# A change to a kernel

A Trainium2 kernel in raw Bass. Each change is traced through the code before it is run; then its result is given, and at the end why.

## The inputs

The reference program's inputs, by name, type and shape:

~~~text
L0_attn_u: float32 [4, 1024, 128]
L0_attn_nu_log: float32 [64]
L0_attn_theta_log: float32 [64]
L0_attn_gamma_log: float32 [64]
L0_attn_B_re: float32 [64, 128]
L0_attn_B_im: float32 [64, 128]
L0_attn_C_re: float32 [128, 64]
L0_attn_C_im: float32 [128, 64]
L0_attn_D: float32 [128, 128]
L0_ffn_ln1_w: float32 [128]
L0_ffn_ln2_w: float32 [128]
L0_ffn_wq: float32 [128, 128]
L0_ffn_wk: float32 [128, 128]
L0_ffn_wv: float32 [128, 128]
L0_ffn_wo: float32 [128, 128]
L0_ffn_gate_w: float32 [8, 128]
L0_ffn_w1: float32 [8, 256, 128]
L0_ffn_w2: float32 [8, 128, 256]
L0_ffn_w3: float32 [8, 256, 128]
~~~

## The kernel

This version passes the check below. Parts that the changes do not touch are left out, as marked.

~~~python
from contextlib import ExitStack
import numpy as np
import concourse.bass as bass
from concourse import mybir
F32 = mybir.dt.float32
BF16 = mybir.dt.bfloat16
I32 = mybir.dt.int32
U32 = mybir.dt.uint32
ALU = mybir.AluOpType
ACT = mybir.ActivationFunctionType
AX_X = mybir.AxisListType.X
P = 128
B, L, H = 4, 1024, 128
NS = 64
NH, HD = 16, 8
NE, INTER = 8, 256
TILES = L // P
HQ = 4
NQ = NH // HQ
QUADS = B * NQ
HALF = 512
# ... lines 22 to 32 left out
CAP_A, CAP_B = EARLY * HALF, 2 * HALF
TILES_A, TILES_B = 56, 24
TILES_T = TILES_A + TILES_B
RW = H + 4
SPARE = 2 * B * L
YR = 8
ROWS_A, ROWS_B = (NE - 1) * CAP_A + TILES_A * P, (NE - 1) * CAP_B + TILES_B * P
BIG = 3.0e38
IC = INTER // P
# ... lines 42 to 56 left out
def build_program(nc, x, nu2, theta2, gamma_row, b_pack, b_swap, c_re_t, c_im_t, d_t, ln1, ln2,
                  wq_t, wk_t, wv_t, wo_t, gate_t, w1_t, w3_t, w2_t, out):
    nc.disable_value_cache = True
    ctx = ExitStack()
    with ctx:
# ... lines 62 to 65 left out
        q_parts = nc.dram_tensor("q_parts", [QUADS * CROSS, HQ * L], BF16).ap()
        k_parts = nc.dram_tensor("k_parts", [QUADS * CROSS, HQ * L], BF16).ap()
        by_token = nc.dram_tensor("by_token", [SPARE + ROWS_A + ROWS_B, H], F32).ap()
        ps = ctx.enter_context(nc.psum_tensor("ps", [P, 8, 512], F32))
        by_expert_rows = nc.dram_tensor("by_expert_rows", [ROWS_A + ROWS_B, RW], F32).ap()
        ws = sb("ws", [P, 4, L])
        wk4 = sb("wk4", [P, 4, L])
        vall = sb("vall", [P, QUADS, TILES, HQ * HD])
        w13 = sb("w13", [P, 2, NE, INTER])
# ... lines 75 to 85 left out
        w2 = sb("w2", [P, NE, IC, H])
# ... lines 87 to 109 left out
        prob = sb("prob", [P, 8, HALF])
        rest = prob[:, 4:8, :].rearrange("p a n -> p (a n)").rearrange("p (w l) -> p w l", w=2)
# ... lines 112 to 142 left out
        h_rows = front[:, 4 * HALF:4 * HALF + 4 * RW].rearrange("p (k c) -> p k c", k=4)
        h_T = front[:, 4 * HALF + 4 * RW:5 * HALF + 4 * RW]
        sorted_rows = vall[:, :, :, :].rearrange("p n t c -> p (n t c)")
        x_nat = sorted_rows[:, 0:12 * RW].rearrange("p (g k c) -> p g k c", g=3, k=4)
        y_nat = wk4[:, :, :].rearrange("p a (b n) -> p (a b) n", n=HALF)
        LAST = 12 * RW
        h_last = sorted_rows[:, LAST:LAST + 4 * RW].rearrange("p (k c) -> p k c", k=4)
        top = sorted_rows[:, LAST + 4 * RW:LAST + 4 * RW + 32].rearrange("p (k e) -> p k e", k=4)
        topi = sorted_rows[:, LAST + 4 * RW + 32:LAST + 4 * RW + 64].bitcast(U32).rearrange("p (k e) -> p k e", k=4)
        topf = sorted_rows[:, LAST + 4 * RW + 64:LAST + 4 * RW + 72].rearrange("p (s k) -> p s k", s=2)
        same = sorted_rows[:, LAST + 4 * RW + 72:LAST + 4 * RW + 84].rearrange("p (g k) -> p g k", g=3)
        dest = sorted_rows[:, LAST + 4 * RW + 96:LAST + 4 * RW + 96 + TILES_T].bitcast(I32).rearrange("p (g k) -> p g k", k=4)
        share = sorted_rows[:, LAST + 4 * RW + 176:LAST + 4 * RW + 176 + TILES_T].rearrange("p (g k) -> p g k", k=4)
        y_two = packs[:, :].rearrange("p (t s h) -> p t s h", t=16, s=2)
        past = front[:, 5 * HALF + 4 * RW:5 * HALF + 4 * RW + TILES_A * NE].rearrange("p (n e) -> p n e", e=NE)
# ... lines 158 to 162 left out
        flat13 = w13[:, :, :, :].rearrange("p j e c -> p (j e c)")
# ... lines 164 to 167 left out
        h_odd = y_nat[:, 6:8, :].rearrange("p a n -> p (a n)")[:, 0:4 * RW].rearrange("p (k c) -> p k c", k=4)
# ... lines 169 to 171 left out
        angle_in, wb_in, w_in, wl_in = sem("angle_in"), sem("wb_in"), sem("w_in"), sem("wl_in")
# ... lines 173 to 199 left out
        q_clear = sem("q_clear")
# ... lines 201 to 206 left out
        zeros, zero_out = sem("zeros"), sem("zero_out")
# ... lines 208 to 227 left out
        def loop(eng, first, end):
            return nc.Fori(first, end, engines=bass.OrderedEngineSet([eng.engine]), hint_back_edge=True)
# ... lines 230 to 254 left out
        FRONT_AT[EARLY] = ((QUADS - 1, 12), (QUADS - 1, 13))
        FRONT_AT[5] = ((12, 14), (13, 0), (13, 8), (13, 10), (13, 14), (13, 14))
        EXTRA = [{} for _ in range(QUADS)]
        def put(q, g, *names):
            EXTRA[q].setdefault(g, []).extend(names)
        for q in range(QUADS):
            put(q, TURN, ("m_own", None))
            if q + 1 < QUADS:
# ... lines 263 to 266 left out
        ITEMS = [UNITS + sum(map(len, EXTRA[q].values())) for q in range(QUADS)]
        def col_pos(v, q):
            return 1 + sum(ITEMS[:q]) + v + sum(len(names) for g, names in EXTRA[q].items() if g < v // HQ)
# ... lines 270 to 275 left out
        ALL_COLS = col_pos(UNITS - 1, QUADS - 1) + 1
        LAST_ROWS = (QUADS - 1) * ROW_ITEMS
# ... lines 278 to 282 left out
        def row_unit(p, opening):
            half, pair, qt, par = p // 16, p % 16 // 8, p % 8 // 2, p % 2
            first = (6 - 2 * (p % 2)) if opening and p < 16 else row_banks(pair_pos(p, opening))
            return half, pair, qt, par, first
        def head_of(v, q):
            return (ONLY_HEADS if q + 1 == QUADS and v >= 4 * HQ else ROW_HEADS)[v % HQ]
        def col_bank(pos):
            return 4 + pos % 3
        X_BANK, FRONT_BANK, UP_BANK, Y_BANK = 0, 1, 2, 6
        def up_bank(j):
            return UP_BANK + (j - J0) % 4 if j >= J0 else 1 + j % 2
        def y_bank(j):
            return Y_BANK + (j - J0 + 1) % 2 if j >= J0 else 3
        FINAL_USER = J0 + 1
        GROUPS_A, GROUPS = TILES_A // 4, TILES_T // 4
        LATE = {J0 + j: item for j, item in {
            1: ("turn_a", 7), 2: ("turn_h", 6), 3: ("project", 7), 4: ("logits", 6), 8: ("ranks", 6),
            11: ("turn_h", 7), 13: ("logits", 7), 17: ("ranks", 7)}.items()}
        LATE_POS = {item: n for n, item in enumerate(LATE.values())}
        scale = float(np.float32(1.0) / np.sqrt(np.float32(HD)))
        @block.sync
        def _(sp):
            for b in range(B):
                sp.dma_start(xacc[:, b * TILES:(b + 1) * TILES, :],
                             x[b].rearrange("(t p) h -> p t h", p=P)).then_inc(x_in[b], 16)
            for dst, src in ((wC[0:NS, 0, :], c_re_t), (wC[NS:P, 0, :], c_im_t),
                             (wC[0:NS, 1, :], c_im_t), (wC[NS:P, 1, :], c_re_t),
                             (wD[:, :], d_t), (ln1c[:, :], ln1), (ln2c[:, :], ln2), (wq[:, :], wq_t), (wk[:, :], wk_t),
# ... lines 311 to 324 stand in the diff
                        sp.wait_ge(ready, b * 2 + w + 1)
                        for j in range(NQ):
                            rows = dram[(b * NQ + j) * CROSS:(b * NQ + j + 1) * CROSS, :]
                            to = rows.rearrange("(o d) (h l) -> (d h) o l", o=PRODUCTS, h=HQ)[:, places[part], :]
                            sp.dma_start(to, parts[32 * j:32 * j + 32, w, part, :].unsqueeze(1)
                                         .to_broadcast([32, PARTS - part, L])).then_inc(parts_out, 16)
            def load_k(n, slot):
                for par in range(2):
                    r = par * ODD + MAX_PARTS
                    sp.dma_start(
                        kpack[r:r + CROSS, slot, :, :],
                        k_parts[bass.ds(n * CROSS, CROSS), :]
                        .rearrange("r (a b l) -> r a b l", b=2, l=L)[:, :, par, :]).then_inc(pack_in[slot], 16)
            def load_q(n, slot, half):
                for par in range(2):
                    r = par * ODD + MAX_PARTS
                    sp.dma_start(
                        qpack[r:r + CROSS, slot, half, :, :],
                        q_parts[bass.ds(n * CROSS, CROSS), :]
                        .rearrange("r (a b l) -> r a b l", b=2, l=L)[:, :, par, half * HALF:(half + 1) * HALF]
                    ).then_inc(pack_in[slot], 16)
            def place_maxima(slot, half):
                for par in range(2):
                    r = par * ODD
                    sp.dma_start(
                        qpack[r:r + MAX_PARTS, slot, half, :, :].rearrange("p a q -> p (a q)"),
                        mtr[16 * par:16 * par + 16, :]).then_inc(m_placed, 16)
            BATCH_PARTS = 16 * 2 * PARTS * NQ
            save_parts(0)
            sp.wait_ge(parts_out, BATCH_PARTS)
            for n in range(2):
                load_k(n, n)
                load_q(n, n, 0)
                load_q(n, n, 1)
            for b in range(1, B):
                save_parts(b)
            sp.wait_ge(col_free, 1)
            place_maxima(0, 0)
            sp.wait_ge(parts_out, B * BATCH_PARTS)
            def sp_quad(q):
                slot = q % 2
                sp.wait_ge(col_free, item_pos("m_own", q) + 1)
                place_maxima(slot, 1)
                if q + 2 < QUADS:
                    sp.wait_ge(col_full, col_pos(JOB - 1, q) + 1)
                    load_q(q + 2, slot, 0)
                sp.wait_ge(col_free, item_pos("m_next", q) + 1)
                place_maxima(1 - slot, 0)
                if q + 2 < QUADS:
                    sp.wait_ge(col_full, col_pos(UNITS - 1, q) + 1)
                    load_k(q + 2, slot)
# ... lines 376 to 381 stand in the diff
                    min_val=0, max_val=ROWS_A + ROWS_B - P,
                    skip_runtime_bounds_check_because="an expert has at most its region's tiles, the last one all of them")[1]
            def load_x(group):
                for k, row in enumerate(rows_of(group)):
                    sp.dma_start(x_nat[:, group % 3, k, :],
                                 by_expert_rows[bass.ds(row, P), :]).then_inc(x_loaded[group % 3], 16)
            def written(groups):
                for r in range(YR):
                    sp.wait_ge(y_out[r], 16 * 4 * len(range(r, groups, YR)))
            def load_y(t):
                if t >= 4:
                    sp.wait_ge(added, t - 3)
                sp.dma_start(y_two[:, t % 4 * 4:t % 4 * 4 + 4, :, :],
                             by_token[t * 2 * HALF:(t + 1) * 2 * HALF, :]
                             .rearrange("(k p s) h -> p k s h", k=4, s=2)).then_inc(y_in[t % 4], 16)
            def store(t):
                sp.wait_ge(added, t + 1)
                sp.dma_start(out[t * HALF:(t + 1) * HALF, :].rearrange("(t p) h -> p t h", p=P),
                             xacc[:, t * 4:t * 4 + 4, :]).then_inc(stored, 16)
            for r in range(2):
                sp.wait_ge(scattered[r], 16 * 4 * EARLY)
            sp.wait_ge(f_tab, 3)
            for group in range(3):
                load_x(group)
            sp.wait_ge(col_free, item_pos("m_own", QUADS - 1) + 1)
            place_maxima((QUADS - 1) % 2, 1)
            for group in range(GROUPS - 3):
                if group + 3 == GROUPS_A:
                    for r in range(2):
                        sp.wait_ge(scattered[r], 16 * 4 * BLOCKS)
                    sp.wait_ge(late_tab, 3)
                sp.wait_ge(x_turned, group + 1)
                sp.wait_ge(dest_ready, group + 1)
                load_x(group + 3)
            written(GROUPS_A)
            for t in range(EARLY):
                load_y(t)
                if t >= 3:
                    store(t - 3)
            for t in range(EARLY - 3, EARLY):
                store(t)
            written(GROUPS)
            for t in range(EARLY, BLOCKS):
                load_y(t)
            for t in range(EARLY, BLOCKS):
                store(t)
# ... lines 428 to 434 stand in the diff
            gp.memset(blank[:, :, 0:H], 0.0).then_inc(zeros, 1)
            gp.memset(blank[:, :, H:H + 1], float(SPARE)).then_inc(zeros, 1)
            gp.memset(blank[:, :, H + 1:RW], -1.0).then_inc(zeros, 1)
            gp.iota(iota8[:, :], pattern=[[1, NE]], base=0, channel_multiplier=0,
                    allow_small_or_imprecise_dtypes=True).then_inc(consts, 1)
            gp.iota(lane[:, :], pattern=[[1, 1]], base=0, channel_multiplier=1,
                    allow_small_or_imprecise_dtypes=True).then_inc(consts, 1)
            gp.iota(token[:, :], pattern=[[2 * P, 4]], base=0, channel_multiplier=2,
                    allow_small_or_imprecise_dtypes=True).then_inc(consts, 1)
            gp.memset(ident[:, :], 0.0).then_inc(consts, 1)
            gp.memset(ones[:, :], 1.0).then_inc(consts, 1)
            gp.memset(power[:, :], -0.5).then_inc(consts, 1)
            gp.iota(iota_t[:, :], pattern=[[1, TILES_A]], base=0, channel_multiplier=0,
                    allow_small_or_imprecise_dtypes=True).then_inc(consts, 1)
            gp.iota(ebase[:, 0, :], pattern=[[CAP_A, NE]], base=0, channel_multiplier=0,
                    allow_small_or_imprecise_dtypes=True).then_inc(consts, 1)
            gp.iota(ebase[:, 1, :], pattern=[[CAP_B, NE]], base=ROWS_A, channel_multiplier=0,
                    allow_small_or_imprecise_dtypes=True).then_inc(consts, 1)
            gp.wait_ge(consts, 9)
            gp.affine_select(out=ident[:, :], in_=ident[:, :], compare_op=ALU.not_equal, fill=1.0,
                             base=0, pattern=[[-1, P]], channel_multiplier=1).then_inc(consts, 1)
            gp.affine_select(out=tri[:, :], in_=ones[:, :], compare_op=ALU.is_gt, fill=0.0,
                             base=0, pattern=[[1, P]], channel_multiplier=-1).then_inc(consts, 1)
            gp.affine_select(out=earlier[:, :].rearrange("p (e f) -> p e f", e=NE),
                             in_=ones[:, 0:NE * NE].rearrange("p (e f) -> p e f", e=NE), compare_op=ALU.is_gt,
                             fill=0.0, base=0, pattern=[[-1, NE], [1, NE]], channel_multiplier=0).then_inc(consts, 1)
            gp.tensor_copy(run[:, 4, :], ebase[:, 0, :]).then_inc(consts, 1)
            def clear_maxima(slot):
                for par in range(2):
                    r = par * ODD
                    gp.memset(qpack[r:r + MAX_PARTS, slot, :, :, :], 0.0).then_inc(q_clear, 1)
# ... lines 466 to 475 left out
            def normalise(dst, src, mean, rstd, n, done, by):
                gp.tensor_tensor(dst, src, mean.to_broadcast([P, TILES, H]), ALU.subtract).then_inc(pool_centred, 1)
                gp.wait_ge(pool_centred, n + 1)
                gp.tensor_tensor(dst, dst, rstd.to_broadcast([P, TILES, H]), ALU.mult).then_inc(done, by)
            def tiles(buf, b):
                return buf[:, bass.ds(b * TILES, TILES), :]
            def keep_z(b, n):
                gp.wait_ge(a_ready, b * TILES + TILES)
                normalise(tiles(zres, b), tiles(xacc, b), mv[:, b % 2, :, 0:1],
                          roots[:, b % 2, 2 * TILES:3 * TILES].unsqueeze(2), n, z_kept, 1)
# ... lines 486 to 498 left out
            def later_roots():
# ... lines 500 to 503 left out
                step(gp.tensor_tensor(y, v, power[:, 0:1].to_broadcast([P, 2 * TILES]), ALU.pow))
# ... lines 505 to 522 left out
            def refill(q):
# ... lines 524 to 527 left out
                clear_maxima(slot)
                gp.wait_ge(q_clear, 2 * q + 6)
# ... lines 530 to 533 left out
            def fold(step, dst, src, part, op):
                step(gp.tensor_tensor(part[:, :, 0:4], src[:, :, 0:4], src[:, :, 4:8], op))
                step(gp.tensor_tensor(part[:, :, 0:2], part[:, :, 0:2], part[:, :, 2:4], op))
                step(gp.tensor_tensor(dst, part[:, :, 0], part[:, :, 1], op))
# ... lines 538 to 550 left out
            def norm_h(t):
# ... lines 552 to 559 left out
                gp.tensor_tensor(rows_for(t)[:, :, 0:H], zres[:, bass.ds(t * 4, 4), :],
                                 rstd.unsqueeze(2).to_broadcast([P, 4, H]), ALU.mult).then_inc(f_norm, 1)
                gp.wait_ge(f_norm, t + 1)
            def pick_two(t):
# ... lines 564 to 568 left out
                for k in range(4):
                    ins = gp.tensor_tensor(above[:, k, :, :], logit[:, k, :].unsqueeze(2).to_broadcast([P, NE, NE]),
                                           logit[:, k, :].unsqueeze(1).to_broadcast([P, NE, NE]), ALU.subtract)
# ... lines 572 to 576 left out
                step(gp.tensor_tensor(by_row(equal), by_row(equal), earlier[:, :].unsqueeze(1)
                                      .to_broadcast([P, 4, NE * NE]), ALU.mult))
# ... lines 579 to 619 left out
            def make_table():
# ... lines 621 to 623 left out
                wide = lambda a: a.unsqueeze(1).to_broadcast([P, n, NE])
# ... lines 625 to 628 left out
                step(gp.tensor_copy(upto, tiles_e))
                step(gp.memset(upto[:, NE - 1:NE], BIG))
                for e in range(1, NE - 1):
                    step(gp.tensor_tensor(upto[:, e:e + 1], upto[:, e - 1:e], tiles_e[:, e:e + 1], ALU.add))
                step(gp.tensor_tensor(past[:, 0:n, :], iota_t[:, 0:n].unsqueeze(2).to_broadcast([P, n, NE]),
                                      wide(upto), ALU.subtract))
                step(gp.tensor_scalar(past[:, 0:n, :], past[:, 0:n, :], 0.0, None, ALU.is_ge))
                step(gp.tensor_tensor(skipped[:, 0:n, :], past[:, 0:n, :], wide(tiles_e), ALU.mult))
                fold(step, expert, past[:, 0:n, :], past[:, 0:n, :], ALU.add)
                fold(step, before, skipped[:, 0:n, :], skipped[:, 0:n, :], ALU.add)
                step(gp.tensor_tensor(offset, iota_t[:, 0:n], before, ALU.subtract))
                step(gp.tensor_scalar(offset, offset, float(P), None, ALU.mult))
                step(gp.tensor_scalar(row, expert, float(CAP_A), None, ALU.mult))
                step(gp.tensor_tensor(row, row, offset, ALU.add))
                gp.tensor_tensor(row_of[:, 0:n], row, lane[:, :].to_broadcast([P, n]), ALU.add).then_inc(f_tab, 1)
                gp.tensor_copy(table[:, 0, 0:n], expert).then_inc(f_tab, 1)
                gp.tensor_copy(table[:, 1, 0:n], row).then_inc(f_tab, 1)
            def sum_early(t):
                gp.wait_ge(col_free, front_pos("project", t) + 1)
                sum_h(t)
                norm_h(t)
            def pick_early(t):
                gp.wait_ge(col_free, front_pos("logits", t) + 1)
                pick_two(t)
                gp.wait_ge(f_gap, t + 1)
            def place_early(t):
# ... lines 655 to 661 stand in the diff
                refill(q)
                pick_early(t)
                place_early(t)
                for n in range(8):
                    gp.wait_ge(col_full, col_pos(min(44 + 3 * n, UNITS - 1), q + 1) + 1)
                    scatter(t, n)
                refill(q + 1)
            sum_early(4)
            pick_early(4)
            refill(12)
            place_early(4)
            sum_early(5)
            for n in range(8):
                scatter(4, n)
            pick_early(5)
            refill(13)
            place_early(5)
            for n in range(8):
                scatter(5, n)
            make_table()
            def scatter_y(j):
                group, k = j // 4, j % 4
                gp.wait_ge(dest_ready, group + 1)
                gp.wait_ge(y_saved, j + 1)
                gp.indirect_dma_start(
                    by_token, bass.IndirectOffsetOnAxis(ap=dest[:, group, k:k + 1], axis=0),
# ... lines 688 to 697 left out
        def _(act):
            for dst, src in ((nu[:, :], nu2), (th[:, :], theta2)):
                act.dma_start(dst, src).then_inc(angle_in, 16)
            for dst, src in ((gam[:, :], gamma_row.to_broadcast([P, P])), (wB[:, 0, :], b_pack), (wB[:, 1, :], b_swap)):
                act.dma_start(dst, src).then_inc(wb_in, 16)
# ... lines 703 to 715 left out
            def normalise(dst, src, t0, negative_mean, rstd, done):
                for t in range(TILES):
                    ins = act.activation(dst(t), src[:, t0 + t, :], ACT.Identity, bias=negative_mean[:, t:t + 1])
# ... lines 719 to 721 left out
                for t in range(TILES):
                    ins = act.activation(dst(t), dst(t), ACT.Copy, scale=rstd[:, t:t + 1])
                ins.then_inc(*done)
            def norm_u(b):
                if b == 2:
                    act.wait_ge(rest_ready, 1)
                some = slice(b * TILES, b * TILES + TILES)
                normalise(lambda t: u_nat[:, t * H:(t + 1) * H], xacc, b * TILES, rx[:, 2, some], rx[:, 1, some],
                          (u_ready, TILES))
# ... lines 731 to 752 left out
                act.wait_ge(z_offset, b + 1)
                for t in range(b * TILES, (b + 1) * TILES):
                    j = t % TILES
                    ins = act.activation(zres[:, t, :], xacc[:, t, :], ACT.Identity, bias=off_za[:, b % 2, 0, j:j + 1],
                                         scale=roots[:, b % 2, 2 * TILES + j:2 * TILES + j + 1])
                ins.then_inc(z_kept, 1)
            def save_v(b, first):
                act.wait_ge(v_done, b + 1)
                for half in range(2):
                    for j in range(NQ):
                        ins = act.activation(
                            vall[:, bass.ds(b * NQ + j, 1), half * 4:half * 4 + 4, :].rearrange("p a t c -> p (a t) c"),
                            ps[:, first + half, :].rearrange("p (t c) -> p t c", t=4)[:, :, 32 * j:32 * j + 32], ACT.Copy)
                ins.then_inc(v_saved, 1)
            def act_batch(b):
                last = b == B - 1
                if b + 2 < B:
                    save_u(b + 2)
                norm_a(b)
                act.wait_ge(a_turned, b + 1)
                act.activation(a_T, bank(0, 2), ACT.Copy, scale=ln1c[:, 0:1]).then_inc(aT_saved, 1)
                if 1 <= b < B - 1:
                    save_v(b - 1, 6)
                if b:
                    act.wait_ge(parts_out, b * (16 * 2 * PARTS * NQ))
                for w in range(2):
# ... lines 779 to 792 stand in the diff
                c = slice(half * HALF, (half + 1) * HALF)
                arcs, sine, cosine = sgn_sin[:, c], x_sin[:, c], bu_back[:, c]
                act.wait_ge(angle_ready, half + 1)
                act.activation(arcs, state_back[:, c], ACT.Abs).then_inc(arc, 1)
                act.activation(sine, state_back[:, c], ACT.Sin, scale=0.5).then_inc(sin_ready, 1)
                act.wait_ge(arc, half + 1)
                act.activation(cosine, arcs, ACT.Sin, scale=-0.5, bias=trig[:, 15:16]).then_inc(sin_ready, 1)
                act.wait_ge(sin_ready, 2 * half + 1)
                act.activation(cos_t[:, c], sine, ACT.Square).then_inc(sines, 1)
                act.wait_ge(sines, half + 1)
                act.activation(cos_t[:, c], cos_t[:, c], ACT.Identity, scale=-2.0, bias=1.0).then_inc(cos_ready, 1)
            def clear_values():
                act.wait_ge(consts, 5)
                act.activation(vpad[:, :, :, :, :].rearrange("p s t h c -> p (s t h c)"),
                               ones[:, 0:1].to_broadcast([P, 2 * TILES * HQ * VW]), ACT.Copy, scale=0.0).then_inc(padded, 1)
                act.wait_ge(padded, 1)
                act.activation(vpad[:, :, :, :, HD:HD + 1].rearrange("p s t h c -> p (s t h) c"),
                               ones[:, 0:2 * TILES * HQ].unsqueeze(2), ACT.Copy).then_inc(padded, 1)
            def clear_maxima(slot):
                for par in range(2):
                    r = par * ODD
                    act.activation(qpack[r:r + MAX_PARTS, slot, :, :, :].rearrange("p f a n -> p (f a n)"),
                                   ones[r:r + MAX_PARTS, 0:1].to_broadcast([MAX_PARTS, 2 * (HQ // 2) * HALF]),
                                   ACT.Copy, scale=0.0).then_inc(q_clear, 1)
            later_squares()
            save_u(0)
# ... lines 819 to 823 left out
            norm_u(1)
            save_u(1)
            norm_u(2)
            for b in range(B):
                act_batch(b)
            def col_copy(name, q, k):
                pos = item_pos(name, q, k)
                act.wait_ge(col_full, pos + 1)
                src = ps[:, col_bank(pos), :]
                if name in ("m_own", "m_next"):
                    ins = act.activation(mtr[:, :], src[0:HQ * 4 * MAX_PARTS, 0:P], ACT.Copy)
                elif name == "turn_a":
                    ins = act.activation(a_T3, src, ACT.Copy)
                elif name == "project":
                    act.wait_ge(h_read, k + 1)
                    ins = act.activation(a_out, src, ACT.Copy)
                elif name == "turn_h":
                    ins = act.activation(h_T, src, ACT.Copy, scale=ln2c[:, 0:1])
                elif name == "logits":
                    ins = act.activation(logit[:, :, :].rearrange("p t e -> p (t e)"), src[:, 0:4 * NE], ACT.Copy)
                else:
                    n = ("prefix", "totals").index(name)
                    ins = act.activation(ranks[:, n, :, :].rearrange("p t e -> p (t e)"), src[:, 0:4 * NE], ACT.Copy)
# ... lines 847 to 853 left out
            def exp_group(g, q):
                for v in range(4 * g, 4 * g + 4):
# ... lines 856 to 858 left out
                    act.activation(prob[:, v % RING, :], bank(col_bank(pos)), ACT.Exp).then_inc(col_free, 1)
# ... lines 860 to 870 left out
            def act_quad(q):
                for g in range(START, 16):
                    exp_group(g, q)
                    if q == QUADS - 1 and g == G0 - 1:
                        save_x(0)
                    if q == QUADS - 1 and g >= G0:
                        j = 2 * (g - G0)
                        gate(j)
                        if j % 4 == 2:
                            save_x(j // 4 + 1)
                        gate(j + 1)
                if q + 1 == QUADS:
                    save_o(UNITS * q, 1)
                    return
                exp_group(0, q + 1)
                save_o(UNITS * q, 1)
                for g in range(1, START):
                    exp_group(g, q + 1)
            def gate(j):
                act.wait_ge(up_done, j + 1)
                if j >= 2:
                    act.wait_ge(hid_done, j - 1)
                if j < J0:
                    ins = act.activation(gact[:, j % 2, :], ps[:, up_bank(j), 0:INTER], ACT.Tanh, scale=0.5)
                else:
                    ins = act.activation(gact[:, j % 2, :], ps[:, up_bank(j), 0:INTER], ACT.Silu)
# ... lines 897 to 903 stand in the diff
            for q in range(QUADS):
                act_quad(q)
            def save_y(j):
                group = j // 4
                act.wait_ge(down_done, j + 1)
                act.wait_ge(dest_ready, group + 1)
                if group >= YR and j % 4 == 0:
                    act.wait_ge(y_out[group % YR], 16 * 4 * (group // YR))
                act.activation(y_nat[:, group % YR, j % 4 * H:(j % 4 + 1) * H],
                               ps[:, y_bank(j), 0:H], ACT.Copy,
                               scale=share[:, group, j % 4:j % 4 + 1]).then_inc(y_saved, 1)
            def late_copy(name, t):
                act.wait_ge(fr_full, LATE_POS[name, t] + 1)
                src = bank(FRONT_BANK)
                if name == "turn_a":
                    ins = act.activation(a_T3, src, ACT.Copy)
                elif name == "turn_h":
                    ins = act.activation(h_T, src, ACT.Copy, scale=ln2c[:, 0:1])
                elif name == "logits":
                    ins = act.activation(logit[:, :, :].rearrange("p t e -> p (t e)"), src[:, 0:4 * NE], ACT.Copy)
                else:
                    ins = act.activation(ranks[:, :, :, :].rearrange("p n t e -> p (n t e)"), src[:, 0:8 * NE], ACT.Copy)
                ins.then_inc(fr_free, 1)
            for j in range(J0, TILES_T):
                gate(j)
                if j >= J0 + 2:
# ... lines 930 to 939 left out
        def _(dve):
# ... lines 941 to 949 left out
            def norm_u(b):
                col = lambda a, t: a[:, bass.ds(b * TILES + t, 1)]
                for t in range(TILES):
                    dve.tensor_scalar(u_nat[:, t * H:(t + 1) * H], tile(xacc, b, t), col(mvx[:, :, 0], t),
                                      col(rx[:, 1, :], t), ALU.subtract, ALU.mult).then_inc(u_ready, 1)
# ... lines 955 to 976 left out
            def mean_and_root(first, last):
                for b in range(first, last):
                    dve.wait_ge(x_in[b], 16)
                some = slice(first * TILES, last * TILES)
                for t in range(first * TILES, last * TILES):
                    ins = dve.bn_stats(st6[:, t, :], xacc[:, t, :])
                step(ins)
                for t in range(first * TILES, last * TILES):
# ... lines 985 to 990 left out
            norm_u(0)
# ... lines 992 to 1008 left out
            def states(step, b):
# ... lines 1010 to 1013 left out
                for half in range(2):
                    c = slice(half * HALF, (half + 1) * HALF)
                    step(dve.tensor_tensor(bu_back[:, c], bu_back[:, c], state_back[:, c], ALU.add))
                    step(dve.tensor_tensor_scan(state_back[:, c], lam[:, 0:1].to_broadcast([P, HALF]), bu_back[:, c],
# ... lines 1018 to 1049 left out
            def split_part(b, w):
                first = 2 + 2 * w if b + 1 < B else 2
# ... lines 1052 to 1054 left out
                dve.scalar_tensor_tensor(rest[:, w, :], bank(first, 2), (scale, 1.0)[w],
                                         parts[:, w, 0, :], ALU.mult, ALU.subtract).then_inc(rest_left, 1)
            def maxima(p0, p1, base, opening=False):
                for p in range(p0, p1):
                    pos = pair_pos(p, opening)
                    half, pair, qt, par, first = row_unit(p, opening)
                    dve.wait_ge(row_full, base + (pos + 1))
                    dve.tensor_reduce(nmax[:, half, par, pair, qt:qt + 1], bank(first, 2), AX_X, ALU.max,
# ... lines 1063 to 1078 left out
            def finish_o(quad, half, full, o_bank, before):
# ... lines 1080 to 1084 left out
                dve.tensor_tensor(
                    att[:, quad // NQ, half * 4:half * 4 + 4, quad % NQ * HQ * HD:(quad % NQ + 1) * HQ * HD]
                    .rearrange("p t (h d) -> p t h d", h=HQ), by_head(o[:, :, 0:HD]),
                    by_head(rden[:, :].unsqueeze(2).to_broadcast([P, 4 * HQ, HD])), ALU.mult).then_inc(row_free, 1)
# ... lines 1089 to 1097 left out
            def dve_quad(i, slot, own, last=False):
# ... lines 1099 to 1103 left out
                if not last:
# ... lines 1105 to 1110 left out
            for i in range(QUADS // 2 - 1):
# ... lines 1112 to 1114 left out
            start += (QUADS - 2) * PER_QUAD
            dve_quad(QUADS // 2 - 1, 0, start)
            start += PER_QUAD
            dve_quad(QUADS // 2 - 1, 1, start, last=True)
# ... lines 1119 to 1137 left out
            def experts_here(first):
                return nc.values_load_multi_w_load_instructions(
                    table[0:1, 0, first:first + 4], engines=bass.OrderedEngineSet([dve.engine]),
                    min_val=0, max_val=NE - 1,
                    skip_runtime_bounds_check_because="the table's experts are sums of seven comparisons")[1]
            def copy_weights(j):
# ... lines 1144 to 1151 left out
                dve.tensor_copy(w_tile[:, j % 3, :].rearrange("p (n c) -> p n c", n=2),
                                w13[:, :, bass.ds(here[j], 1), :].rearrange("p n a c -> p n (a c)")
                                ).then_inc(w_copied, 1)
            def find_dest(group, before):
                dve.wait_ge(x_loaded[group % 3], 16 * 4 * (group // 3 + 1))
                first, second, main, change = (x_nat[:, group % 3, :, H + n] for n in range(4))
                rows = row_of[:, 4 * group:4 * group + 4]
                dve.tensor_tensor(same[:, 0, :], second, rows, ALU.is_equal)
                dve.scalar_tensor_tensor(same[:, 1, :], first, float(SPARE), rows, ALU.is_ge,
# ... lines 1161 to 1163 left out
                dve.tensor_tensor(same[:, 0, :], same[:, 0, :], first, ALU.add).then_inc(dve_self, 1)
# ... lines 1165 to 1173 left out
            def late_front(t):
# ... lines 1175 to 1218 left out
                for s in range(2):
                    ins = dve.tensor_tensor(pick[:, s, :, :], iota8[:, :].unsqueeze(1).to_broadcast([P, 4, NE]),
                                            topf[:, s, :].unsqueeze(2).to_broadcast([P, 4, NE]), ALU.is_equal)
# ... lines 1222 to 1248 left out
                wide = lambda a: a.unsqueeze(1).to_broadcast([P, n, NE])
# ... lines 1250 to 1256 left out
                step(dve.tensor_tensor(past[:, 0:n, :], iota_t[:, 0:n].unsqueeze(2).to_broadcast([P, n, NE]),
# ... lines 1258 to 1263 left out
                step(dve.tensor_scalar(offset, offset, float(P), float(ROWS_A), ALU.mult, ALU.add))
                step(dve.scalar_tensor_tensor(row, expert, float(CAP_B), offset, ALU.mult, ALU.add))
                dve.tensor_tensor(row_of[:, TILES_A:TILES_T], row, lane[:, :].to_broadcast([P, n]),
# ... lines 1267 to 1283 left out
            for j in range(TILES_T):
                if j == 2 * (9 - G0) + 1:
                    finish_o(QUADS - 1, 0, O_LAST + 1, X_BANK, start + count[0])
                    count[0] += 1
                if j == J0:
                    save_early_y(J0 - 2)
                    save_early_y(J0 - 1)
                    finish_o(QUADS - 1, 1, O_LAST + 2, FINAL_BANK, start + count[0])
# ... lines 1292 to 1307 left out
        def _(pe):
# ... lines 1309 to 1340 left out
            def score_row(p, kh, slot, base, opening=False):
                half, pair, qt, par, first = row_unit(p, opening)
# ... lines 1343 to 1345 left out
                ins = pe.matmul(bank(first + kh), qpack[r:r + ROWS, slot, half, pair, qt * P:(qt + 1) * P],
# ... lines 1347 to 1359 left out
            def project_v(t0, t1, first=0):
                for t in range(t0, t1):
                    c = slice(t * P, (t + 1) * P)
                    ins = pe.matmul(bank(first, 2)[:, c], a_T[:, c], wv[:, :], start=(t % 4 == 0), stop=True,
                                    skip_group_check=True)
                return ins
            def batch(b):
                if b + 2 < B:
                    turn_u(b + 2)
                product_bu(b + 1)
                if b:
                    pe.wait_ge(y_taken, b + 1)
                    project_v(0, TILES, first=6).then_inc(v_done, 1)
                if b + 2 < B:
                    pe.wait_ge(uT_saved, b + 3)
                turn_a(b)
                pe.wait_ge(aT_saved, b + 1)
                pe.wait_ge(bu_read, b + 2)
                for i, w in enumerate((wq, wk)):
                    project_half(w, 2 + 2 * i, 0)
                    project_half(w, 2 + 2 * i, 1).then_inc(qk_done, 1)
                pe.wait_ge(v_saved, b)
                pe.wait_ge(y_taken, b + 1)
                product_y(b + 1)
                if b == B - 2:
                    project_v(0, TILES).then_inc(v_done, 1)
                    pe.wait_ge(v_saved, b + 1)
            def last_half(b):
# ... lines 1388 to 1394 stand in the diff
                unused_products(24)
                turn_a(b)
                score_unit(2)
                score_unit(3)
                pe.wait_ge(aT_saved, b + 1)
                unused_products(4)
                project_half(wq, 2, 0)
                score_unit(4)
                unused_products(4)
                project_half(wq, 2, 1).then_inc(qk_done, 1)
                score_unit(5)
                unused_products(4)
                score_unit(6)
                unused_products(4)
                score_unit(7)
                unused_products(4)
                pe.wait_ge(rest_left, 2 * b + 3)
                project_half(wk, 2, 0)
                score_unit(8)
                unused_products(4)
                project_half(wk, 2, 1).then_inc(qk_done, 1)
                score_unit(9)
                unused_products(4)
                project_v(0, 4)
                score_unit(10)
# ... lines 1420 to 1444 left out
            def weigh_values(g, q):
                pe.wait_ge(col_free, col_pos(4 * g + 3, q) + 1)
                for v in range(4 * g, 4 * g + 4):
                    head = head_of(v, q)
                    kt = g % TILES
                    pe.matmul(ps[32 * head:32 * head + VW, PV_BANK, :], vpad[:, q % 2, kt, head, :],
                              prob[:, v % RING, :],
# ... lines 1452 to 1458 left out
            def front_item(name, t, out, late=False):
# ... lines 1460 to 1467 left out
                elif name == "project":
# ... lines 1469 to 1471 left out
                elif name == "turn_h":
# ... lines 1473 to 1478 left out
                elif name == "logits":
# ... lines 1480 to 1505 left out
            def experts_of(first):
                return nc.values_load_multi_w_load_instructions(
                    table[0:1, 0, first:first + 4], engines=bass.OrderedEngineSet([pe.engine]),
# ... lines 1509 to 1520 left out
            def up(j):
# ... lines 1522 to 1527 left out
                elif j < J0 + 4:
# ... lines 1529 to 1539 left out
            def down(j, e):
# ... lines 1541 to 1546 left out
                elif j >= J0 + 2:
                    pe.wait_ge(y_saved, j - 1)
                for c in range(IC):
                    ins = pe.matmul(ps[:, y_bank(j), 0:H], hid[:, j % 4, c * P:(c + 1) * P],
                                    w2[:, bass.ds(e, 1), c, :].rearrange("p a h -> p (a h)"),
# ... lines 1552 to 1557 left out
            def group(g, q, opening=False):
# ... lines 1559 to 1561 left out
                has_next = q + 1 < QUADS
                if g % 8 == 0:
                    pe.wait_ge(m_placed, 32 * job + 32 * (g // 8 + 1))
                if has_next and g == 4:
                    pe.wait_ge(pack_in[1 - slot], PACK * (i + slot + 1))
                    pe.wait_ge(q_clear, 2 * q + 4)
                def row(k, kh):
                    if g < 4:
                        score_row(LEAD + 2 * g + k, kh, slot, lines, opening)
                    elif has_next:
# ... lines 1572 to 1583 left out
                    if not opening:
                        weigh_values(15, q - 1)
                else:
                    if g == 1:
                        pe.wait_ge(vpad_in, q + 1)
                    if g % 8 == 1 and not (opening and g == 1):
                        pe.wait_ge(o_saved, job + g // 8)
                    weigh_values(g - 1, q)
                if g == 2 and not opening:
                    turn_o(job - 1, lines + O_LATE, row_banks(O_LATE))
                if g == 10 and has_next:
                    turn_o(job, lines + O_OWN, row_banks(O_OWN))
                if g == 9 and not has_next:
                    pe.wait_ge(x_saved, 3)
                    turn_o(job, O_LAST, X_BANK)
                for name, t in EXTRA[q].get(g, ()):
                    if name in ("m_own", "m_next"):
                        turn_maxima(job + ("m_own", "m_next").index(name) + 1, item_pos(name, q))
                    else:
                        col_item(name, t, q)
            for p in range(12, 16):
                score_unit(p)
            pe.wait_ge(rest_left, 2 * B + 2)
            pe.wait_ge(v_saved, B)
            score_unit(16)
            score_unit(17)
            turn_maxima(0, 0)
            for p in range(18, LEAD):
                score_unit(p)
            pe.wait_ge(wl_in, 16 * 3)
            expert = []
            def pe_tile(j, up_done_before=False):
                if not up_done_before:
                    up(j)
                if j >= 2 and j not in (J0, J0 + 1):
                    down(j - 2, expert[j - 2])
                if j % 4 == 2 and j + 2 < TILES_T:
                    turn_x(j // 4 + 1)
                    if j + 2 == TILES_A:
                        pe.wait_ge(late_tab, 3)
                    expert.extend(experts_of(j + 2))
                if j in LATE:
                    late_item(*LATE[j])
            for q in range(QUADS):
                for g in range(16):
                    group(g, q, opening=q == 0 and g < START)
                    if q + 1 == QUADS and g == G0 - 1:
                        pe.wait_ge(f_tab, 3)
                        pe.wait_ge(row_free, O_LAST)
                        turn_x(0)
                        expert.extend(experts_of(0))
                    if q + 1 == QUADS and g >= G0:
                        pe_tile(2 * (g - G0), up_done_before=True)
                        pe_tile(2 * (g - G0) + 1)
            weigh_values(15, QUADS - 1)
            down(J0 - 2, expert[J0 - 2])
            turn_o(2 * QUADS - 1, O_LAST + 1, FINAL_BANK)
            down(J0 - 1, expert[J0 - 1])
            for j in range(J0, TILES_T):
                pe_tile(j)
            down(TILES_T - 2, expert[TILES_T - 2])
            down(TILES_T - 1, expert[TILES_T - 1])
_OUT = ((B * L, H), "float32")
def kernel(**inputs):
    import concourse.bacc as _bacc
    from concourse.bass_utils import run_bass_kernel_spmd as _run
    g = {k.split("_", 1)[1].replace("attn_", "").replace("ffn_", ""): np.asarray(v) for k, v in inputs.items()}
    flat = np.ascontiguousarray
    by_quad = lambda w: flat(w.reshape(NQ, HQ, HD, H).transpose(0, 2, 1, 3).reshape(H, H).T)
    arrays = {
        "x": flat(g["u"]),
        "nu2": flat(np.concatenate([g["nu_log"]] * 2)[:, None]),
        "theta2": flat(np.concatenate([g["theta_log"]] * 2)[:, None]),
# ... lines 1657 to 1663 left out
        "w1_t": flat(g["w1"].transpose(2, 0, 1)), "w3_t": flat(g["w3"].transpose(2, 0, 1)),
        "w2_t": flat(g["w2"].reshape(NE, H, IC, P).transpose(3, 0, 2, 1)),
# ... lines 1666 to 1672 left out
~~~

## The check

Each version is built for the chip and then run in the instruction-level simulator with its race detector on. The run must end, and the outputs must be finite and agree with the reference within bounds. A version can fail by a data race, a semaphore race, a deadlock, NaN or inf, wrong values, a read of memory that it has not written, or a refusal by the build. The simulator fills memory that was never written with NaN and refuses most reads of bytes that still belong to an earlier tile.

## Change 1, to the kernel above

~~~diff
--- before.py
+++ after.py
@@ -311,14 +311,15 @@
                              (wv[:, :], wv_t), (wo[:, :], wo_t), (wgate[:, :], gate_t)):
                 sp.dma_start(dst, src).then_inc(w_in, 16)
             sp.wait_ge(zeros, 3)
-            FILL = (ROWS_A + ROWS_B) // (16 * P)
             every = by_expert_rows.rearrange("(n p r) h -> p n (r h)", p=P, r=4)
-            for k in range(4):
-                sp.dma_start(every[:, FILL * k:FILL * k + FILL, :],
-                              prob[:, 0:2, :].rearrange("p a n -> p (a n)")[:, 0:4 * RW].unsqueeze(1)
-                              .to_broadcast([P, FILL, 4 * RW])).then_inc(zero_out, 16)
-            for dst, src in ((w13[:, 0], w1_t), (w13[:, 1], w3_t), (w2[:, :], w2_t)):
-                sp.dma_start(dst, src).then_inc(wl_in, 16)
+            PIECES = (19, 19, 10, 10, 9, 9)
+            def fill_rows(k):
+                first = sum(PIECES[:k])
+                sp.dma_start(every[:, first:first + PIECES[k], :],
+                             w13[:, 0].rearrange("p e i -> p (e i)")[:, 0:4 * RW].unsqueeze(1)
+                             .to_broadcast([P, PIECES[k], 4 * RW])).then_inc(zero_out, 16)
+            fill_rows(0)
+            fill_rows(1)
             def save_parts(b):
                 for part, ready in enumerate((hi_ready, mid_ready, lo_ready)):
                     for w, (dram, places) in enumerate(((q_parts, Q_PLACES), (k_parts, K_PLACES))):
@@ -376,6 +377,12 @@
                     load_q(q + 2, slot, 1)
             for q in range(QUADS - 1):
                 sp_quad(q)
+                if q < 4:
+                    fill_rows(2 + q)
+                elif q < 7:
+                    sp.wait_ge(zero_out, 16 * 6)
+                    dst, src = ((w13[:, 0], w1_t), (w13[:, 1], w3_t), (w2[:, :], w2_t))[q - 4]
+                    sp.dma_start(dst, src).then_inc(wl_in, 16)
             def rows_of(group):
                 return nc.values_load_multi_w_load_instructions(
                     table[0:1, 1, 4 * group:4 * group + 4], engines=bass.OrderedEngineSet([sp.engine]),
@@ -428,7 +435,7 @@
             sp.wait_ge(stored, 16 * BLOCKS)
         @block.gpsimd
         def _(gp):
-            blank = prob[:, 0:2, :].rearrange("p a n -> p (a n)")[:, 0:4 * RW].rearrange("p (r c) -> p r c", r=4)
+            blank = w13[:, 0].rearrange("p e i -> p (e i)")[:, 0:4 * RW].rearrange("p (r c) -> p r c", r=4)
             gp.iota(x_cos, pattern=[[1, L]], base=0, channel_multiplier=0,
                     allow_small_or_imprecise_dtypes=True).then_inc(steps_in, 1)
             gp.memset(kpack[0:MAX_PARTS, :, :, :], 1.0).then_inc(pads, 1)
@@ -655,7 +662,7 @@
                 place_tokens(t, lambda: gp.wait_ge(col_free, front_pos("totals", t) + 1))
             for q in range(NQ):
                 refill(q)
-            gp.wait_ge(zero_out, 16 * 4)
+            gp.wait_ge(zero_out, 16 * 6)
             for t in range(4):
                 q = FRONT_AT[t][0][0]
                 sum_early(t)
@@ -779,14 +786,16 @@
                     act.wait_ge(qk_done, b * 2 + (w + 1))
                     act.activation(parts[:, w, 0, :], bank(2 if last else 2 + 2 * w, 2), ACT.Copy,
                                    scale=(scale, 1.0)[w]).then_inc(hi_ready, 1)
+                if b + 3 < B:
+                    norm_u(b + 3)
                 if not last:
                     keep_z(b)
                 if b == 1:
+                    clear_maxima(0)
+                if b == 2:
                     clear_values()
-                if 1 <= b < B - 1:
-                    clear_maxima(b - 1)
-                if b + 3 < B:
-                    norm_u(b + 3)
+                if last:
+                    clear_maxima(1)
                 if b >= B - 2:
                     save_v(b, 0)
             def table(half):
@@ -897,7 +906,6 @@
                 ins.then_inc(gate_done, 1)
             act.wait_ge(col_full, 1)
             act.activation(mtr[:, :], ps[0:HQ * 4 * MAX_PARTS, col_bank(0), 0:P], ACT.Copy).then_inc(col_free, 1)
-            act.wait_ge(zero_out, 16 * 4)
             act.wait_ge(lo_ready, 2 * B)
             for g in range(START):
                 exp_group(g, 0)
@@ -1388,7 +1396,7 @@
                 pe.wait_ge(y_taken, b + 1)
                 pe.wait_ge(bu_read, b + 1)
                 pe.wait_ge(pack_in[0], PACK)
-                pe.wait_ge(q_clear, 4)
+                pe.wait_ge(q_clear, 2)
                 pe.wait_ge(pads, 3)
                 score_unit(0)
                 score_unit(1)
~~~

### Trace

1. The hunks, in order.
 - SP, start: the fill of `by_expert_rows` becomes six pieces (`PIECES`). Its source moves from `prob` to `w13[:, 0]`. Only pieces 0 and 1 are issued here, and the three weight loads (`wl_in`) leave this place.
 - SP, quad loop: `fill_rows(2 + q)` for q = 0..3. For q = 4, 5, 6 there is a wait on `zero_out` and one weight load each.
 - Pool: `blank` becomes a view of `w13[:, 0]`.
 - Pool: the `zero_out` wait rises from 64 to 96.
 - ACT, `act_batch`: `norm_u(b + 3)` moves before `keep_z`; `clear_maxima(0)` runs at b = 1, `clear_values` at b = 2, `clear_maxima(1)` at b = 3.
 - ACT: the wait on `zero_out` before the first `exp_group` is removed.
 - PE, `last_half`: the `q_clear` wait drops from 4 to 2.

2. Do the pieces cover the array? The calls reach `place_early(5)` and `EARLY` is the block after 5, with an entry of its own in `FRONT_AT`, so `EARLY` = 6. `CAP_A` = 3072 and `CAP_B` = 1024. `ROWS_A` = 7·3072 + 56·128 = 28672 and `ROWS_B` = 7·1024 + 24·128 = 10240, in total 38912. `every` has n = 38912 / 512 = 76 blocks. The old `FILL` is 19, and 4·19 = 76. The new sum is 19+19+10+10+9+9 = 76, with firsts 0, 19, 38, 48, 58, 67. The last piece ends at 76. Coverage is exact.

3. Is the new source large enough and written? `w13[:, 0]` holds 8·256 = 2048 floats per partition, and 4·RW = 4·132 = 528. The three memsets cover columns 0..127, 128, and 129..131 of all four rows, under the same view of the bytes. SP has `sp.wait_ge(zeros, 3)` before fill 0. The operands are SBUF for Pool and for the DMA, both legal. This closes.

4. Can a weight load overwrite the blank rows while a fill still reads them? The loads follow `sp.wait_ge(zero_out, 16 * 6)`. Six fills at 16 each give exactly 96, so the wait needs all six complete. The Trainium skill's DMA page says that only a full count means the data landed. Here the full sum is required, so intermediate counts cannot satisfy it. The Pool wait of 96 before the first scatter has the same basis. The order of the other uses of `w13`, such as DVE's `copy_weights`, rests on lines left out and is not guessed at.

5. Does removing the ACT wait expose `prob`? It guarded `exp_group` writes to `prob` against the fill's reads. No fill reads `prob` now. `rest`, which is `prob[:, 4:8]`, is still guarded by `act.wait_ge(lo_ready, 2 * B)` and by the left-out DVE order. This closes for the printed lines.

6. Do the `q_clear` counts still hold? `clear_maxima(0)` at b = 1 adds 2, and `clear_maxima(1)` at b = 3 adds 2. `last_half` scores quad 0 in slot 0, so 2 is the right need. Slot 1 is first used at `has_next and g == 4`, where `pe.wait_ge(q_clear, 2 * q + 4)` needs 4 at q = 0. That covers both ACT clears. Pool's first refill clear waits for 2·0 + 6 = 6, three clears of two. Whether Pool's clear could run before ACT's second one depends on the left-out lines of `refill`. If it waits for quad 0, as a clear of slot 0 must, ACT has left `act_batch(3)` by then.

7. Does `norm_u(3)` before `keep_z(0)` break anything? At b = 0 it was already in the same batch, later. It writes `u_nat` from `xacc` and `rx`. Both orders come after `save_u(2)` in the same ACT stream. `keep_z(0)` reads `xacc` and writes `zres`, disjoint from `u_nat` under the printed names. No cycle is visible.

8. Who waits for the moved loads? PE has, after the loop over `range(18, LEAD)`:
 `pe.wait_ge(wl_in, 16 * 3)`
 and only then `for q in range(QUADS): for g in range(16): group(g, q, ...)`. No hunk touches this line. In the passing version the loads were issued by SP near its start, with only `zeros` before them, so 48 arrived independently of PE.

9. Where do the 48 come from now? The first `wl_in` increment is issued when q == 4 in SP's loop, after `sp_quad(0)` to `sp_quad(4)`. The other two follow `sp_quad(5)` and `sp_quad(6)`. SP's stream is in program order for waits and issues, so all of `sp_quad(0)` must pass first.

10. Can `sp_quad(0)` pass before PE enters its quad loop? Its first wait is `sp.wait_ge(col_free, item_pos("m_own", 0) + 1)`. `m_own` is put into `EXTRA[0]` at `TURN` and is issued by PE inside `group(TURN, 0)`. Position 0 of the column items is the opening `turn_maxima(0, 0)`, freed by ACT's first `col_free` increment. Position 1 upward belongs to the loop, since `col_pos(v, q)` begins at 1. ACT's `exp_group` and `col_copy` only free items that PE has made full; `col_copy` shows `act.wait_ge(col_full, pos + 1)`. So before the loop `col_free` can reach 1 only, while SP needs at least 2.

11. Is there another way past? The next SP wait, `sp.wait_ge(col_full, col_pos(JOB - 1, 0) + 1)`, is an increment made by PE for a column unit of quad 0, also within the loop. Could a pre-loop `score_unit` supply it? Those calls make row units, counted by `row_full` in `maxima`, not column items. Could `wl_in` be raised elsewhere? The threshold 16·3 equals the three removed loads exactly in the passing version, and no other printed line increments it.

12. The cycle is therefore: PE waits for `wl_in` = 48; SP issues those loads only after `sp_quad(4)` to `sp_quad(6)`; SP stands in `sp_quad(0)` on `col_free` from ACT; ACT stands in `exp_group(0, 0)` on column output from PE. At that point `wl_in` is 0, `zero_out` can be at most 32, and Pool's wait for 96 would not be met either.

13. Would Pool's new wait alone stall? `refill(0)` to `refill(3)` come before it, and `fill_rows(5)` follows `sp_quad(3)`, so it asks for quad 3's columns only. That alone looks feasible once PE runs, but PE does not get there.

14. Ranking: the PE wait for `wl_in` is met on every schedule, before the first group of quad 0. Nothing in the earlier pre-loop work shows a race or an unwritten read in the printed lines. The forecast is a hang: PE, SP and ACT wait on each other, with DVE and Pool behind them.

Verdict before the run: it deadlocks (chance of passing: 3 in 100).

### Result

The version deadlocked.

~~~text
DeadlockException: Deadlock detected!
simulate(): machine quiescent with 17 timeline(s) still parked — deadlock:
  core 0 I-10575: parked on SemWait { wait: SyncWait { sync_type: semaphore, id: 107, ant_name: Some("wl_in"), wait_mode: sem_ge_imm, wait_value: Some(48), wait_reg: None }, receive_overhead_ns: 12 }
  core 0 I-1181: parked on SemWait { wait: SyncWait { sync_type: semaphore, id: 157, ant_name: Some("col_full"), wait_mode: sem_ge_imm, wait_value: Some(67), wait_reg: None }, receive_overhead_ns: 8 }
  core 0 I-209: parked on SemWait { wait: SyncWait { sync_type: semaphore, id: 158, ant_name: Some("col_free"), wait_mode: sem_ge_imm, wait_value: Some(26), wait_reg: None }, receive_overhead_ns: 0 }
  core 0 I-2962: parked on SemWait { wait: SyncWait { sync_type: semaphore, id: 157, ant_name: Some("col_full"), wait_mode: sem_ge_imm, wait_value: Some(2), wait_reg: None }, receive_overhead_ns: 4 }
  core 0 I-7262: parked on SemWait { wait: SyncWait { sync_type: semaphore, id: 155, ant_name: Some("row_full"), wait_mode: sem_ge_imm, wait_value: Some(25), wait_reg: None }, receive_overhead_ns: 7 }
[cut]
~~~

## Trying a fix

Steps 8 to 12 found it. The message's `wl_in` 48 is PE's wait; `col_free` 26 is SP in `sp_quad(0)`; `col_full` 2 is ACT in `exp_group(0, 0)`. PE's wait must move past quad 6 yet precede every weight read.

~~~diff
--- before.py
+++ after.py
@@ -1619,5 +1619,4 @@
             for p in range(18, LEAD):
                 score_unit(p)
-            pe.wait_ge(wl_in, 16 * 3)
             expert = []
             def pe_tile(j, up_done_before=False):
@@ -1634,4 +1633,6 @@
                     late_item(*LATE[j])
             for q in range(QUADS):
+                if q == 8:
+                    pe.wait_ge(wl_in, 16 * 3)
                 for g in range(16):
                     group(g, q, opening=q == 0 and g < START)
~~~

At q == 8 PE has issued all that `sp_quad(6)` asks for, so the three loads can finish without it. The expert matmuls begin only in the last quad, and DVE's weight copies likely follow row units issued after the wait. The risk is a left-out reader of `w13` that is ordered otherwise, or a fault in the late fills or clears that the deadlock hid. Both seem smaller than the case for passing. Chance of passing: 84 in 100.

The patched version passed the check.

The pass confirms that the deadlock is gone and that no second fault shows in the simulator; it was not run on a chip. The patch cures the cycle and keeps the whole change. That DVE's reads of `w13` also come after the loads rests on lines left out, so outside the simulator's pass it is not shown here. The try's matching of `col_free` 26 and `col_full` 2 to engines rests partly on left-out lines, as does the forecast's remark on DVE.

## Why change 1 failed

A wait must not stand before work that its own increments need. The rule comes from the code: semaphores and in-order streams. Before the change SP issued the three weight loads near its start, behind `zeros` only, so PE's wait before the loop needed nothing from PE's quads. A chip would hang too, since the semaphore can never reach its threshold; that was not run.

The trace in hindsight. The forecast was right. Step 9, which places the `wl_in` increments after `sp_quad(4)` to `sp_quad(6)`, and step 10, which limits `col_free` to 1 before the loop, decided it, and both hold.

Recounted: 7·3072 + 7168 = 28672, 7·1024 + 3072 = 10240, the sum over 512 is 76, and the pieces total 76.

Steps 4 and 6 leave doubts on left-out lines: the order of the other uses of `w13`, and whether Pool's clears in `refill` follow ACT's. The patched version keeps those lines, so its pass settles them for the simulator only. Step 13's view that Pool's wait for 96 is feasible is borne out there as well.

To carry over. When a load is moved later in one engine's stream, find every wait on its semaphore and check that nothing the loading engine waits for before it reaches the load is produced only after one of those waits.
